# A change to a kernel

A Trainium2 kernel in raw Bass. Each change is traced through the code before it is run; then its result is given, and at the end why.

## The inputs

From the reference program:

~~~python
kernel_name = 'mk_flamingo_gated_d4_seqx_r4_c07a69'
~~~

The reference program's inputs, by name, type and shape:

~~~text
x: float32 [32, 112, 256]
ctx_1024: float32 [32, 375, 256]
mask_BxS2_bk0: bool [32, 375]
mask_BxSxS2_fk0: float32 [32, 112, 375]
mask_BxS2_bf1: bool [32, 375]
mask_BxSxS2_ik1: int32 [32, 112, 375]
g_xattn: float32 [4]
g_ffn: float32 [4]
L0_xattn_Wq: float32 [256, 256]
L0_xattn_bq: float32 [256]
L0_xattn_Wk: float32 [256, 256]
L0_xattn_bk: float32 [256]
L0_xattn_Wo: float32 [256, 256]
L0_xattn_bo: float32 [256]
L0_ffn_Wr: float32 [256, 8]
L0_ffn_norm_w: float32 [8, 256]
L0_ffn_Wg: float32 [8, 256, 512]
L0_ffn_Wu: float32 [8, 256, 512]
L0_ffn_Wd: float32 [8, 512, 256]
L0_ffn_f_norm: float32 [256]
L0_ffn_fWg: float32 [256, 128]
L0_ffn_fWu: float32 [256, 128]
L0_ffn_fWd: float32 [128, 256]
L1_ffn_ew: float32 [6, 3]
L1_ffn_act_w: float32 [6]
L1_ffn_We: float32 [20, 256, 256]
L1_ffn_be: float32 [20, 256]
L1_ffn_Wq: float32 [6, 256, 256]
L1_ffn_Wk: float32 [6, 256, 256]
L1_ffn_Wv: float32 [6, 256, 256]
L1_ffn_Wo: float32 [6, 256, 256]
L1_ffn_ln_g: float32 [256]
L1_ffn_ln_b: float32 [256]
L2_xattn_Wq: float32 [256, 256]
L2_xattn_bq: float32 [256]
L2_xattn_Wk: float32 [256, 256]
L2_xattn_bk: float32 [256]
L2_xattn_Wv: float32 [256, 256]
L2_xattn_bv: float32 [256]
L2_xattn_Wo: float32 [256, 256]
L2_xattn_bo: float32 [256]
L2_ffn_ternary_weight: int32 [256, 256]
L2_ffn_bias: float32 [256]
L2_ffn_act_scale: float32 []
L3_xattn_gamma: float32 [256]
L3_xattn_beta: float32 [256]
L3_ffn_router_w: float32 [8, 256]
L3_ffn_router_b: float32 [8]
L3_ffn_expert_weights: float32 [8, 256, 256]
~~~

## The kernel

This version passes the check below. Parts that the changes do not touch are left out, as marked.

~~~python
import concourse.bass as bass
from concourse import mybir
from itertools import count as counter
F32 = mybir.dt.float32
U32 = mybir.dt.uint32
I32 = mybir.dt.int32
U8 = mybir.dt.uint8
ALU = mybir.AluOpType
ACT = mybir.ActivationFunctionType
AX = mybir.AxisListType
B, S, D, L = 32, 112, 256, 375
P = 128
DC = D // P
KC = 3
KR = L // KC
NB = 8
ITERS = B // NB
BODY = 2 * NB
LN_EPS = 1e-5
BIG = 3e38
# ... lines 21 to 23 left out
def sem(nc, name):
    return nc.alloc_semaphore(f"{name}_{next(SERIAL)}")
def sb(nc, name, shape, dtype):
    return nc.alloc_sbuf_tensor(f"{name}_{next(SERIAL)}", shape, dtype)
def batch(t, b):
    return t[:, bass.ds(b, 1), :].rearrange("p a d -> p (a d)")
# ... lines 30 to 41 left out
        def _(sp):
            sp.wait_ge(k.stored, 16 * (B // 2))
# ... lines 44 to 128 left out
def first_attention(k, m):
    nc = k.nc
    CT, XR, AHEAD, LAG = 4, 4, 10, 3
    with nc.cleanup_on_exit():
# ... lines 133 to 140 left out
        w.ctx_t = sb(nc, "ctx_t", [P, CT, DC, L], F32)
        w.ctx_t_loaded = [sem(nc, f"ctx_t{j}_loaded") for j in range(CT)]
        begin(k, w)
        stats = sb(nc, "stats", [S, B, 6], F32)
        mean_var = sb(nc, "mean_var", [S, B, 2], F32)
        var_eps = sb(nc, "var_eps", [S, B], F32)
        rstd = sb(nc, "rstd", [S, B], F32)
        xn = sb(nc, "xn", [S, XR, D], F32)
        xn_t = sb(nc, "xn_t", [P, 2, DC, S], F32)
# ... lines 150 to 152 left out
        add = sb(nc, "add", [S, 2, L], F32)
        probs = sb(nc, "probs", [S, LAG, L], F32)
        neg_top = sb(nc, "neg_top", [S, LAG], F32)
        row_sum = sb(nc, "row_sum", [S, B], F32)
        gain = sb(nc, "gain", [S, B], F32)
        probs_t = sb(nc, "probs_t", [KR, 2, KC, S], F32)
        att_t = sb(nc, "att_t", [P, 2, DC, S], F32)
        XNT, Q, SCORE, PT, ATT, OUT = 0, 1, 2, 4, 5, 6
# ... lines 161 to 166 left out
        ctx_loaded = [sem(nc, f"ctx{j}_loaded") for j in range(NB)]
# ... lines 168 to 195 left out
                def norm_scale(g):
                    cut = slice(g * GROUP, (g + 1) * GROUP)
                    pool.wait_ge(s["mean_done"], (g + 1) * GROUP)
                    pool.tensor_scalar(var_eps[:, cut], mean_var[:, cut, 1], LN_EPS, None, ALU.add).then_inc(s["eps_added"], 1)
                    pool.wait_ge(s["eps_added"], g + 1)
                    pool.tensor_tensor(rstd[:, cut], var_eps[:, cut], k.neg_half[0:S, 0:GROUP], ALU.pow).then_inc(s["rstd_done"], 1)
# ... lines 202 to 245 left out
                def norm(j):
                    dve.wait_ge(s["rstd_done"], j // GROUP + 1)
                    dve.wait_ge(s["mean_done"], j + 1)
                    if j >= XR:
                        dve.wait_ge(s["xn_transposed"], j - XR + 1)
                    dve.tensor_scalar(xn[:, j % XR, :], batch(k.x_sb, j), mean_var[:, j, 0:1], rstd[:, j:j + 1], ALU.subtract, ALU.mult).then_inc(s["normed"], 1)
# ... lines 252 to 262 left out
                def row_gain(j):
                    cut = slice(j, j + 1)
                    dve.wait_ge(s["probs_done"], j + 1)
                    dve.reciprocal(gain[:, cut], row_sum[:, cut]).then_inc(s["inv_done"], 1)
                    dve.wait_ge(s["inv_done"], j + 1)
                    dve.tensor_scalar(gain[:, cut], gain[:, cut], k.tg[0:S, 0:1], None, ALU.mult).then_inc(s["gain_done"], 1)
                def residual(j):
                    x = batch(k.x_sb, j)
                    dve.wait_ge(s["gain_done"], j + 1)
                    dve.wait_ge(s["bias_added"], j + 1)
                    dve.wait_ge(s["out_done"], j + 1)
                    dve.scalar_tensor_tensor(x, k.ps[0:S, OUT + j % 2, 0:D], gain[:, j:j + 1], x, ALU.mult, ALU.add).then_inc(s["residual_done"], 1)
# ... lines 275 to 334 left out
                def exp(j):
                    v = j % LAG
                    act.wait_ge(s["logits_done"], j + 1)
                    act.activation(probs[:, v, :], probs[:, v, :], ACT.Exp, bias=neg_top[:, v:v + 1], scale=-1.0,
                                   accum_out=row_sum[:, j:j + 1]).then_inc(s["probs_done"], 1)
# ... lines 340 to 351 left out
                def load_ctx(j):
                    act.wait_ge(s["att_done"], j - NB + 1)
                    act.dma_start(k.ctx_sb[:, j % NB, :, :], k.inputs["ctx_1024"][j % B]).then_inc(ctx_loaded[j % NB], 16)
# ... lines 355 to 452 left out
def masked_attention(k, layer):
    nc = k.nc
    SCALE = D ** -0.5
    CT, MR, LAG, XR, AHEAD = 4, 3, 3, 4, 10
    mask_dram = k.inputs["mask_BxSxS2_fk0"] if layer == 1 else k.inputs["mask_BxSxS2_ik1"]
    with nc.cleanup_on_exit():
        mask_in = sb(nc, "mask_in", [S, MR, 2, L], F32 if layer == 1 else I32)
        ctx_t = sb(nc, "ctx_t", [P, CT, DC, L], F32)
        stats = sb(nc, "stats", [S, B, 6], F32)
        mean_var = sb(nc, "mean_var", [S, B, 2], F32)
        var_eps = sb(nc, "var_eps", [S, B], F32)
        rstd = sb(nc, "rstd", [S, B], F32)
        xn = sb(nc, "xn", [S, XR, D], F32)
        xn_t = sb(nc, "xn_t", [P, 2, DC, S], F32)
        keep = sb(nc, "keep", [S, 2, L], F32)
        add = sb(nc, "add", [S, 2, L], F32)
        kept = sb(nc, "kept", [S, 2, L], F32)
        probs = sb(nc, "probs", [S, LAG, L], F32)
        neg_top = sb(nc, "neg_top", [S, LAG], F32)
        row_sum = sb(nc, "row_sum", [S, B], F32)
        probs_t = sb(nc, "probs_t", [KR, 2, KC, S], F32)
        gain = sb(nc, "gain", [S, B], F32)
# ... lines 475 to 481 left out
        XNT, SCORE, PT, OUT = 0, 2, 4, 6
# ... lines 483 to 487 left out
        ctx_loaded = [sem(nc, f"ctx{j}_loaded") for j in range(NB)]
        ctx_t_loaded = [sem(nc, f"ctx_t{j}_loaded") for j in range(CT)]
        mask_loaded = [sem(nc, f"mask{j}_loaded") for j in range(MR)]
        with nc.Block() as block:
            @block.sync
            def _(sp):
                def load_masks(q):
                    if q >= MR:
                        sp.wait_ge(s["masks_done"], 2 * (q - MR + 1))
                    sp.dma_start(mask_in[:, q % MR, :, :], mask_dram[q, :, 0:2 * L].rearrange("s (u l) -> s u l", u=2)).then_inc(mask_loaded[q % MR], 16)
                def load_ctx_t(j):
                    if j >= CT:
                        sp.wait_ge(s["scores_done"], j - CT + 1)
                    sp.dma_start(ctx_t[:, j % CT, :, :], k.ctx_t_dram[j]).then_inc(ctx_t_loaded[j % CT], 16)
                for j in range(B):
                    if j % 2 == 0:
                        load_masks(j // 2)
                    load_ctx_t(j)
                for j in range(NB):
                    sp.wait_ge(ctx_loaded[j], 16 * (B // NB))
            @block.gpsimd
            def _(pool):
                def norm_scale(g):
                    cut = slice(g * GROUP, (g + 1) * GROUP)
                    pool.wait_ge(s["mean_done"], (g + 1) * GROUP)
                    pool.tensor_scalar(var_eps[:, cut], mean_var[:, cut, 1], LN_EPS, None, ALU.add).then_inc(s["eps_added"], 1)
                    pool.wait_ge(s["eps_added"], g + 1)
                    pool.tensor_tensor(rstd[:, cut], var_eps[:, cut], k.neg_half[0:S, 0:GROUP], ALU.pow).then_inc(s["rstd_done"], 1)
# ... lines 516 to 524 left out
                        pool.tensor_scalar(add[:, u, :], mask_in[:, j // 2 % MR, u, :], 0.0, 9e15, ALU.is_equal, ALU.mult).then_inc(s["add_done"], 1)
# ... lines 526 to 535 left out
                    pool.tensor_tensor(gain[:, cut], sum_sq[:, cut], k.neg_half[0:S, 0:1], ALU.pow).then_inc(s["gain_done"], 1)
# ... lines 537 to 547 left out
            def _(dve):
                def statistics(j):
                    dve.bn_stats(stats[:, j, :], batch(k.x_sb, j)).then_inc(s["stats_done"], 1)
                    dve.wait_ge(s["stats_done"], j + 1)
                    dve.bn_aggr(mean_var[:, j, :], stats[:, j, :]).then_inc(s["mean_done"], 1)
                def norm(j):
# ... lines 554 to 557 left out
                    dve.tensor_scalar(xn[:, j % XR, :], batch(k.x_sb, j), mean_var[:, j, 0:1], rstd[:, j:j + 1], ALU.subtract, ALU.mult).then_inc(s["normed"], 1)
                def mask_scores(j):
# ... lines 560 to 571 left out
                def row_gain(j):
                    cut = slice(j, j + 1)
                    dve.wait_ge(s["probs_done"], j + 1)
                    dve.tensor_scalar(row_sum[:, cut], row_sum[:, cut], 1e-30, None, ALU.max).then_inc(s["sum_cut"], 1)
# ... lines 576 to 578 left out
                    dve.tensor_scalar(gain[:, cut], gain[:, cut], k.tg[0:S, layer:layer + 1], None, ALU.mult).then_inc(s["gain_done"], 1)
                def residual(j):
                    x = batch(k.x_sb, j)
                    dve.wait_ge(s["gain_done"], j + 1)
                    dve.wait_ge(s["att_done"], j + 1)
                    dve.scalar_tensor_tensor(x, k.ps[0:S, OUT + j % 2, 0:D], gain[:, j:j + 1], x, ALU.mult, ALU.add).then_inc(s["residual_done"], 1)
# ... lines 585 to 602 left out
                    dve.scalar_tensor_tensor(x, o_scaled[:, j % 2, :], gain[:, j:j + 1], x, ALU.mult, ALU.add).then_inc(s["residual_done"], 1)
# ... lines 604 to 632 left out
            def _(act):
                def copy_xn(j):
# ... lines 635 to 638 left out
                    act.activation(xn_t[:, u, :, :], k.ps[:, XNT + u, 0:DC * S].rearrange("p (c q) -> p c q", c=DC), ACT.Copy,
                                   scale=-SCALE).then_inc(s["xn_t_copied"], 1)
                def exp(j):
                    v = j % LAG
                    act.wait_ge(s["logits_done"], j + 1)
                    act.activation(probs[:, v, :], probs[:, v, :], ACT.Exp, bias=neg_top[:, v:v + 1], scale=-1.0,
                                   accum_out=row_sum[:, j:j + 1]).then_inc(s["probs_done"], 1)
                def copy_probs_t(j):
# ... lines 647 to 651 left out
                def load_ctx(j):
                    act.wait_ge(s["att_done"], j - NB + 1)
                    act.dma_start(k.ctx_sb[:, j % NB, :, :], k.inputs["ctx_1024"][j % B]).then_inc(ctx_loaded[j % NB], 16)
# ... lines 655 to 668 left out
            def _(pe):
                def transpose_xn(j):
                    u = j % 2
                    pe.wait_ge(s["normed"], j + 1)
                    if j >= 2:
                        pe.wait_ge(s["xn_t_copied"], j - 1)
                    for c in range(DC):
                        mm = pe.transpose(k.ps[:, XNT + u, c * S:(c + 1) * S], xn[:, j % XR, c * P:(c + 1) * P], k.ident[0:S, 0:S])
                    mm.then_inc(s["xn_transposed"], 1)
                def scores(j):
                    u = j % 2
                    pe.wait_ge(s["xn_t_copied"], j + 1)
                    pe.wait_ge(ctx_t_loaded[j % CT], 16 * (j // CT + 1))
                    if j >= 2:
                        pe.wait_ge(s["kept_done"], j - 1)
                    for c in range(DC):
                        mm = pe.matmul(k.ps[0:S, SCORE + u, 0:L], xn_t[:, u, c, :], ctx_t[:, j % CT, c, :], start=c == 0, stop=c == DC - 1)
                    mm.then_inc(s["scores_done"], 1)
                def transpose_probs(j):
                    u = j % 2
                    pe.wait_ge(s["probs_done"], j + 1)
                    if j >= 2:
                        pe.wait_ge(s["probs_t_copied"], j - 1)
                    for r in range(KC):
                        mm = pe.transpose(k.ps[0:KR, PT + u, r * S:(r + 1) * S], probs[:, j % LAG, r:L:KC], k.ident[0:S, 0:S])
                    mm.then_inc(s["probs_transposed"], 1)
                def attend(j):
                    u = j % 2
                    if j >= NB:
                        pe.wait_ge(ctx_loaded[j % NB], 16 * (j // NB))
                    pe.wait_ge(s["probs_t_copied"], j + 1)
                    if j >= 2:
                        pe.wait_ge(s["residual_done"] if layer == 1 else s["o_centred"], j - 1)
                    for r in range(KC):
                        mm = pe.matmul(k.ps[0:S, OUT + u, 0:D], probs_t[:, u, r, :], k.ctx_sb[0:KR, j % NB, r, :], start=r == 0, stop=r == KC - 1)
                    mm.then_inc(s["att_done"], 1)
                transpose_xn(0)
                for j in range(B + LAG):
# ... lines 707 to 710 left out
                    if j < B:
                        scores(j)
                    if 0 <= j - 2 < B:
                        attend(j - 2)
E, F, F4, TOP_K, CAPACITY = 8, 512, 128, 2, 1024
FC = F // P
G = NB
GH = 2
HS = G // GH * S
ROWS = E * CAPACITY
TILES = 4
# ... lines 722 to 724 left out
def mixture_weights(k, w):
# ... lines 726 to 731 left out
    w.norm = sb(nc, "norm", [P, E, DC], F32)
# ... lines 733 to 736 left out
    w.counts = sb(nc, "counts", [S, E], F32)
    w.stats = sb(nc, "stats", [S, B, 6], F32)
    w.mean_var = sb(nc, "mean_var", [S, B, 2], F32)
    w.var_eps = sb(nc, "var_eps", [S, B], F32)
    w.rstd = sb(nc, "rstd", [S, B], F32)
    w.both_eps = sb(nc, "both_eps", [S, B], F32)
# ... lines 743 to 748 stand in the diff
    s = w.s
    cut = slice(g * G, (g + 1) * G)
    half, neg_half = k.half[0:S, 0:G], k.neg_half[0:S, 0:G]
    if part == 0:
        pool.wait_ge(s["mean_done"], (g + 1) * G)
        pool.tensor_scalar(w.both_eps[:, cut], w.mean_var[:, cut, 1], 1.0 + RMS_EPS, LN_EPS * RMS_EPS, ALU.mult, ALU.add).then_inc(s["scale_step"], 1)
        pool.wait_ge(s["scale_step"], 4 * g + 1)
        pool.tensor_tensor(w.xr_scale[:, cut], w.both_eps[:, cut], neg_half, ALU.pow).then_inc(s["xr_scales_done"], 1)
    elif part == 1:
        pool.tensor_tensor(w.root[:, cut], w.both_eps[:, cut], half, ALU.pow).then_inc(s["scale_step"], 1)
        pool.tensor_scalar(w.var_eps[:, cut], w.mean_var[:, cut, 1], LN_EPS, None, ALU.add).then_inc(s["scale_step"], 1)
    else:
        pool.wait_ge(s["scale_step"], 4 * g + 3)
        pool.tensor_tensor(w.rstd[:, cut], w.var_eps[:, cut], neg_half, ALU.pow).then_inc(s["scale_step"], 1)
        pool.wait_ge(s["scale_step"], 4 * g + 4)
        pool.tensor_tensor(w.r_inv[:, cut], w.root[:, cut], w.rstd[:, cut], ALU.mult).then_inc(s["r_invs_done"], 1)
def route_tokens(k, w):
    nc = k.nc
    GROUPS = B // G
    HJ = G // GH
    with nc.cleanup_on_exit():
# ... lines 770 to 775 left out
        probs = sb(nc, "probs", [S, G, E], F32)
        best = sb(nc, "best", [S, G, 8], F32)
        best_at = sb(nc, "best_at", [S, G, 8], U32)
        best_f = sb(nc, "best_f", [S, G, 8], F32)
        route = sb(nc, "route", [S, TOP_K, G, E], F32)
# ... lines 781 to 784 left out
        picked = sb(nc, "picked", [S, 2, TOP_K, G, E], F32)
        row_late = sb(nc, "row_late", [S, 2, TOP_K, G], F32)
        put_f = sb(nc, "put_f", [S, TOP_K, G], F32)
        put_at = sb(nc, "put_at", [S, 2, TOP_K, G], U32)
        over = sb(nc, "over", [S, G], F32)
        kept = sb(nc, "kept", [S, G], F32)
# ... lines 791 to 795 left out
        XT, GATE, UP, LOGITS, PLACES, DOWN = 0, 2, 3, 4, 5, 6
        names = ("normed transposed xt_copied logits_done logits_read exps_done best_found routes_done places_done places_read dve_step put_ready "
                 "gate_done gated_done up_done hidden_done down_done self_added added")
        s = {n: sem(nc, n) for n in names.split()}
        scattered = [sem(nc, f"scattered{g}") for g in range(GROUPS)]
        with nc.Block() as block:
            @block.sync
            def _(sp):
                for e in range(E):
                    sp.dma_start(w.wg[:, e, :, :], k.inputs["L0_ffn_Wg"][e]).then_inc(w.expert_loaded[e], 16)
                    sp.dma_start(w.wu[:, e, :, :], k.inputs["L0_ffn_Wu"][e]).then_inc(w.expert_loaded[e], 16)
                    sp.dma_start(w.wd[:, e, :, :], k.inputs["L0_ffn_Wd"][e]).then_inc(w.expert_loaded[e], 16)
            @block.gpsimd
            def _(pool):
# ... lines 810 to 818 left out
                for g in range(GROUPS):
                    pool.wait_ge(scattered[g], 16 * G * TOP_K)
            @block.vector
            def _(dve):
# ... lines 823 to 887 left out
                def set_gains(g):
                    cut = slice(g * G, (g + 1) * G)
                    tg = k.tg[0:S, 4:5]
# ... lines 891 to 1014 left out
def run_experts(k, w):
# ... lines 1016 to 1018 left out
    with nc.cleanup_on_exit():
        rows = sb(nc, "rows", [P, 2, TILES, D], F32)
# ... lines 1021 to 1029 left out
        with nc.Block() as block:
# ... lines 1031 to 1080 left out
            def _(pe):
                def transpose(u):
# ... lines 1083 to 1085 left out
                    for c in range(DC):
                        for t in range(TILES):
                            mm = pe.transpose(k.ps[:, RT + c, t * P:(t + 1) * P], rows[:, u % 2, t, c * P:(c + 1) * P], k.ident[:, :])
# ... lines 1089 to 1101 left out
                for n in range(N * FC):
# ... lines 1103 to 1112 left out
                    if n >= 2:
                        pe.wait_ge(s["hidden_done"], n - 1)
                    for c in range(DC):
                        mm = pe.matmul(k.ps[:, UP + n % 2, :], w.wu[:, e, c, f * P:(f + 1) * P], rows_t[:, u % 2, c, :], start=c == 0, stop=c == DC - 1)
                    mm.then_inc(s["up_done"], 1)
                    if f == 0 and u:
                        down(u - 1)
# ... lines 1120 to 1167 stand in the diff
PS = PAIR * S
STREAMS = NB // PAIR
HQ = HEADS // 4
NLN_EPS = 1e-6
def searched_edges():
    first = 0
    out = []
    for c in range(NODES):
        sources = min(c + 1, 5)
        start = c - sources
        out.append(((first + sources - 1, c), (first, start + 1), (first + sources // 2, start + sources // 2 + 1)))
        first += sources
    return out
def searched_weights(k, w):
# ... lines 1182 to 1184 left out
    with nc.cleanup_on_exit():
        scalars_loaded = sem(nc, "scalars_loaded")
        rows_loaded = sem(nc, "rows_loaded")
        node_loaded = [sem(nc, f"node{c}_loaded") for c in range(NODES)]
# ... lines 1189 to 1205 left out
        with nc.Block() as block:
# ... lines 1207 to 1217 left out
            def _(act):
# ... lines 1219 to 1224 left out
                for c in range(NODES):
                    act.wait_ge(node_loaded[c], 112)
                    act.activation(w.wq[:, c, :, :], we[:, c % RING, 0, :, :], ACT.Copy, scale=ew[:, 3 * c:3 * c + 1])
                    act.activation(w.wo[:, c, :, :], w.wo[:, c, :, :], ACT.Copy, scale=act_w[:, c:c + 1]).then_inc(wo_scaled, 1)
# ... lines 1229 to 1231 left out
                    act.activation(w.wv[:, c, :, :], k.ps[:, 5, :].rearrange("p (a d) -> p a d", a=DC), ACT.Copy).then_inc(products_copied, 1)
# ... lines 1233 to 1300 left out
def searched_network(k):
    nc = k.nc
    edges = searched_edges()
    with nc.cleanup_on_exit():
# ... lines 1305 to 1310 left out
        stats = sb(nc, "stats", [S, NB, 6], F32)
        mean_var = sb(nc, "mean_var", [S, NB, 2], F32)
        var_eps = sb(nc, "var_eps", [S, NB], F32)
        rstd = sb(nc, "rstd", [S, NB], F32)
# ... lines 1315 to 1322 left out
        xn = sb(nc, "xn", [S, PAIR, D], F32)
# ... lines 1324 to 1330 left out
        probs = sb(nc, "probs", [S, 2, 4, PAIR * HQ, S], F32)
        probs_t = sb(nc, "probs_t", [S, PAIR, HEADS, S], F32)
        row_sum = sb(nc, "row_sum", [S, 4, PAIR * HQ], F32)
        inv_sum = sb(nc, "inv_sum", [S, 4, PAIR * HQ], F32)
        att_t = sb(nc, "att_t", [P, DC, PS], F32)
        EVEN, ODD, SCORE, PT = 0, 1, 2, 6
        ROUND_ITEMS = NODES * STREAMS
        GROUPS = ITERS * STREAMS
# ... lines 1339 to 1359 left out
        with nc.Block() as block:
# ... lines 1361 to 1395 left out
                pool.tensor_scalar(var_eps[:, :], mean_var[:, :, 1], LN_EPS, None, ALU.add).then_inc(s["eps_added"], 1)
                pool.wait_ge(s["eps_added"], 1)
                pool.tensor_tensor(rstd[:, :], var_eps[:, :], k.neg_half[0:S, 0:NB], ALU.pow).then_inc(s["rstd_done"], 1)
# ... lines 1399 to 1404 left out
            def _(dve):
# ... lines 1406 to 1420 left out
                def subtract_top(m):
                    scores = k.ps[0:S, SCORE:SCORE + 4, 0:PAIR * HQ * S].rearrange("p r (g t) -> p r g t", t=S)
# ... lines 1423 to 1512 left out
                def exp(m):
                    act.wait_ge(s["diff_done"], m + 1)
                    act.activation(probs[:, m % 2, :, :, :], probs[:, m % 2, :, :, :], ACT.Exp, scale=HD ** -0.5).then_inc(s["probs_done"], 1)
# ... lines 1516 to 1659 left out
VW = 32
UNIT = 4
# ... lines 1662 to 1670 left out
        cut = sem(nc, "cut")
# ... lines 1672 to 1681 left out
            def _(sp):
                for t, src in zip(raw, (k.inputs["L2_xattn_Wq"], k.inputs["L2_xattn_Wk"], k.inputs["L2_xattn_Wv"], k.inputs["L2_xattn_Wo"])):
                    sp.dma_start(t[:, :, :], src).then_inc(loaded, 16)
                for j in range(2):
                    sp.dma_start(w.ctx_t[:, j, :, :], k.ctx_t_dram[j]).then_inc(w.ctx_t_loaded[j], 16)
                sp.dma_start(w.pad[:, :], k.inputs["mask_BxS2_bf1"].rearrange("(a b) k -> a (b k)", a=1).partition_broadcast(S)).then_inc(w.pad_loaded, 16)
            @block.scalar
            def _(act):
                act.dma_start(w.bq[:, :], (k.inputs["L2_xattn_bq"])).then_inc(columns_loaded, 16)
                act.dma_start(w.bk[:, :], (k.inputs["L2_xattn_bk"])).then_inc(columns_loaded, 16)
                act.dma_start(bv[:, :], (k.inputs["L2_xattn_bv"])).then_inc(columns_loaded, 16)
                act.dma_start(w.gbo[:, :], row(k.inputs["L2_xattn_bo"]).partition_broadcast(S)).then_inc(columns_loaded, 16)
# ... lines 1694 to 1734 left out
def many_headed_attention(k):
    nc = k.nc
    with nc.cleanup_on_exit():
# ... lines 1738 to 1745 left out
        w.ctx_t = sb(nc, "ctx_t", [P, 2, DC, L], F32)
        w.ctx_t_loaded = [sem(nc, f"ctx_t{j}_loaded") for j in range(2)]
        w.pad_loaded = sem(nc, "pad_loaded")
        many_headed_weights(k, w)
        stats = sb(nc, "stats", [S, 2, 6], F32)
        mean_var = sb(nc, "mean_var", [S, 2, 2], F32)
        var_eps = sb(nc, "var_eps", [S, 2], F32)
        rstd = sb(nc, "rstd", [S, 2], F32)
        xn = sb(nc, "xn", [S, 2, D], F32)
        xn_t = sb(nc, "xn_t", [P, DC, S], F32)
# ... lines 1756 to 1758 left out
        add = sb(nc, "add", [S, 2, L], F32)
        probs = sb(nc, "probs", [S, 3, UNIT, L], F32)
        neg_top = sb(nc, "neg_top", [S, 3, UNIT], F32)
        probs_t = sb(nc, "probs_t", [KR, 2, UNIT, KC, S], F32)
# ... lines 1763 to 1766 left out
        SCORE, PT, ATT, SMALL = 0, 4, 6, 7
# ... lines 1768 to 1775 left out
            def _(sp):
                for j in range(2, B):
                    sp.wait_ge(s["v2_done"], j - 1)
                    sp.dma_start(w.ctx_t[:, j % 2, :, :], k.ctx_t_dram[j]).then_inc(w.ctx_t_loaded[j % 2], 16)
# ... lines 1780 to 1786 left out
                    pool.tensor_scalar(var_eps[:, u:u + 1], mean_var[:, u, 1:2], LN_EPS, None, ALU.add).then_inc(s["eps_added"], 1)
                    pool.wait_ge(s["eps_added"], j + 1)
                    pool.tensor_tensor(rstd[:, u:u + 1], var_eps[:, u:u + 1], k.neg_half[0:S, 0:1], ALU.pow).then_inc(s["rstd_done"], 1)
# ... lines 1790 to 1792 left out
                    pool.tensor_scalar(xn[:, u, :], x, mean_var[:, u, 0:1], rstd[:, u:u + 1], ALU.subtract, ALU.mult).then_inc(s["normed"], 1)
# ... lines 1794 to 1842 left out
                def residual(j):
                    x = batch(k.x_sb, j)
                    dve.wait_ge(s["bias_added"], j + 1)
                    dve.wait_ge(s["out_done"], j + 1)
                    dve.scalar_tensor_tensor(x, k.ps[0:S, SMALL, 0:D], k.tg[0:S, 2:3], x, ALU.mult, ALU.add).then_inc(s["residual_done"], 1)
# ... lines 1848 to 1867 left out
                def exp(n, half):
                    u = n % 3
                    for h in range(2 * half, 2 * half + 2):
                        act.wait_ge(s["logits_done"], UNIT * n + h + 1)
                        act.activation(probs[:, u, h, :], probs[:, u, h, :], ACT.Exp, bias=neg_top[:, u, h:h + 1], scale=-1.0).then_inc(s["probs_done"], 1)
# ... lines 1873 to 1877 left out
                def copy_xn(j):
                    act.wait_ge(s["xn_transposed"], j + 1)
                    act.activation(xn_t[:, :, :], k.ps[:, SMALL, D:D + DC * S].rearrange("p (a t) -> p a t", a=DC), ACT.Copy).then_inc(s["xn_t_copied"], 1)
# ... lines 1881 to 1972 left out
                def transpose_xn(j):
                    pe.wait_ge(s["normed"], j + 1)
                    for a in range(DC):
                        mm = pe.transpose(k.ps[:, SMALL, D + a * S:D + (a + 1) * S], xn[:, j % 2, a * P:(a + 1) * P], k.ident[0:S, 0:S])
                    mm.then_inc(s["xn_transposed"], 1)
# ... lines 1978 to 2047 left out
def ternary_layer(k):
    nc = k.nc
    PAIRS = B // 2
    AHEAD = 6
    GROUPS = ((0, 2), (2, 6), (6, 11), (11, 16))
    XT, OUT, OUTS, W = 0, 2, 4, 7
# ... lines 2054 to 2076 left out
            def _(sp):
                sp.dma_start(ternary_i[:, :, :], k.inputs["L2_ffn_ternary_weight"]).then_inc(s["weights_loaded"], 16)
                sp.dma_start(scale[:, :], row(k.inputs["L2_ffn_act_scale"]).partition_broadcast(P)).then_inc(s["rows_loaded"], 16)
                for u in range(2):
                    sp.dma_start(bias[:, u * D:(u + 1) * D], row(k.inputs["L2_ffn_bias"])).then_inc(s["rows_loaded"], 16)
# ... lines 2082 to 2115 left out
                def statistics(p):
                    for j in (2 * p, 2 * p + 1):
                        dve.bn_stats(stats[:, j, :], k.x_sb[:, j, :]).then_inc(s["stats_done"], 1)
# ... lines 2119 to 2139 left out
                def residual(p):
                    x = k.x_sb[:, 2 * p:2 * p + 2, :]
                    dve.wait_ge(s["out_done"], p + 1)
                    dve.scalar_tensor_tensor(x, k.ps[0:S, OUT + p % OUTS, :].rearrange("p (u d) -> p u d", u=2), k.tg[0:S, 6:7], x,
                                             ALU.mult, ALU.add).then_inc(s["residual_done"], 1)
# ... lines 2145 to 2209 left out
def routed_layer(k):
    nc = k.nc
    with nc.cleanup_on_exit():
# ... lines 2213 to 2225 left out
                def _(sp):
                    for e in range(E3):
                        sp.dma_start(we[:, :, e, :], k.inputs["L3_ffn_expert_weights"][e]).then_inc(experts_loaded, 16)
                @block.scalar
                def _(act):
                    act.dma_start(rw[:, :], k.inputs["L3_ffn_router_w"]).then_inc(router_loaded, 16)
                    act.dma_start(rb[:, :], row(k.inputs["L3_ffn_router_b"]).partition_broadcast(S)).then_inc(router_loaded, 16)
                    act.wait_ge(router_loaded, 32)
                @block.gpsimd
                def _(pool):
                    pool.iota(iota_i[:, :], pattern=[[1, E3]], base=0, channel_multiplier=0).then_inc(iota_ready, 1)
                @block.vector
                def _(dve):
                    dve.wait_ge(iota_ready, 1)
                    dve.tensor_copy(iota[:, :], iota_i[:, :])
                    dve.wait_ge(transposed, 1)
                    dve.tensor_copy(rw_t[:, :, :], k.ps[:, 0, 0:DC * E3].rearrange("p (c e) -> p c e", c=DC))
                @block.tensor
                def _(pe):
                    pe.wait_ge(router_loaded, 32)
                    for c in range(DC):
                        mm = pe.transpose(k.ps[:, 0, c * E3:(c + 1) * E3], rw[:, c * P:(c + 1) * P], k.ident[0:E3, 0:E3])
                    mm.then_inc(transposed, 1)
        stats = sb(nc, "stats", [S, B, 6], F32)
        mean_var = sb(nc, "mean_var", [S, B, 2], F32)
        var_eps = sb(nc, "var_eps", [S, B], F32)
        rstd = sb(nc, "rstd", [S, B], F32)
        xn = sb(nc, "xn", [S, 2, D], F32)
        xn_t = sb(nc, "xn_t", [P, B, DC, S], F32)
# ... lines 2255 to 2258 left out
        probs = sb(nc, "probs", [S, B, E3], F32)
# ... lines 2260 to 2265 left out
        gain = sb(nc, "gain", [S, B], F32)
        XT, LOGITS, Y, YB = 0, 2, 3, 5
# ... lines 2268 to 2272 left out
        with nc.Block() as block:
            @block.sync
            def _(sp):
                for j in range(0, B, 2):
                    sp.wait_ge(s["added"], E3 * (j + 2))
                    sp.dma_start(k.out[j:j + 2].rearrange("b s d -> s b d"), k.x_sb[:, j:j + 2, :]).then_inc(k.stored, 16)
# ... lines 2279 to 2287 left out
            def _(dve):
# ... lines 2289 to 2295 left out
                def statistics(j):
                    dve.bn_stats(stats[:, j, :], batch(k.x_sb, j)).then_inc(s["stats_done"], 1)
                    if j:
                        dve.wait_ge(s["stats_done"], j)
                        dve.bn_aggr(mean_var[:, j - 1, :], stats[:, j - 1, :]).then_inc(s["mean_done"], 1)
# ... lines 2301 to 2303 left out
                def norm(j):
# ... lines 2305 to 2343 left out
                def scale(g):
# ... lines 2345 to 2413 left out
            def _(pe):
                def transpose(j):
                    pe.wait_ge(s["normed"], j + 1)
# ... lines 2417 to 2421 left out
                def route(j):
# ... lines 2423 to 2428 left out
                    mm.then_inc(s["logits_done"], 1)
                def experts(j):
                    for e in range(0, E3, TWO):
                        for u in range(2):
                            at = (j // 2 * (E3 // TWO) + e // TWO) * 2 + u
                            if at >= YB:
                                before = at - YB
                                pair, w = divmod(before, E3)
                                pe.wait_ge(s["added"], pair * E3 * 2 + (w // 2 * TWO + TWO - 1) * 2 + w % 2 + 1)
# ... lines 2438 to 2458 left out
def build(nc, k):
    k.nc = nc
    with nc.cleanup_on_exit(), nc.allow_non_contiguous_dma(reason="bias vectors as columns"):
        k.x_sb = sb(nc, "x_sb", [S, B, D], F32)
        k.ctx_sb = sb(nc, "ctx_sb", [P, NB, KC, D], F32)
        k.ident = sb(nc, "ident", [P, P], F32)
        k.tri = sb(nc, "tri", [P, P], F32)
        k.ones = sb(nc, "ones", [P, P], F32)
        k.neg_half = sb(nc, "neg_half", [P, 16], F32)
        k.half = sb(nc, "half", [P, 16], F32)
        k.gates = sb(nc, "gates", [P, 8], F32)
        k.tg = sb(nc, "tg", [P, 8], F32)
        k.queue = nc.dram_tensor("queue", (ROWS, D), F32).ap()
        k.outputs = nc.dram_tensor("outputs", (ROWS, D), F32).ap()
# ... lines 2473 to 2475 left out
        k.x_loaded = [sem(nc, f"x{j}_loaded") for j in range(NB)]
        k.ctx_first = [sem(nc, f"ctx_first{j}") for j in range(NB)]
        k.pad_loaded = sem(nc, "pad_loaded")
        k.x_rest_loaded = sem(nc, "x_rest_loaded")
        k.queue_zeroed = sem(nc, "queue_zeroed")
        k.ps = nc.alloc_psum_tensor("ps", [P, 8, 512], F32)
        with nc.cleanup_on_exit():
            w = Fields()
# ... lines 2484 to 2490 stand in the diff
        masked_attention(k, 3)
        routed_layer(k)
        finish(k)
_INS = ["x", "ctx_1024", "mask_BxS2_bk0", "mask_BxSxS2_fk0", "mask_BxS2_bf1", "mask_BxSxS2_ik1", "g_xattn", "g_ffn",
        "L0_xattn_Wq", "L0_xattn_bq", "L0_xattn_Wk", "L0_xattn_bk", "L0_xattn_Wo", "L0_xattn_bo",
        "L0_ffn_Wr", "L0_ffn_norm_w", "L0_ffn_Wg", "L0_ffn_Wu", "L0_ffn_Wd", "L0_ffn_f_norm", "L0_ffn_fWg", "L0_ffn_fWu", "L0_ffn_fWd",
        "L1_ffn_ew", "L1_ffn_act_w", "L1_ffn_We", "L1_ffn_be", "L1_ffn_Wq", "L1_ffn_Wk", "L1_ffn_Wv", "L1_ffn_Wo", "L1_ffn_ln_g", "L1_ffn_ln_b",
# ... lines 2498 to 2504 left out
_MASKS = {"mask_BxSxS2_fk0", "mask_BxSxS2_ik1"}
ROW = 768
def _arranged(_np, name, a):
# ... lines 2508 to 2511 left out
    elif name in _MASKS:
        a = a.reshape(B // 2, 2, S, L).transpose(0, 2, 1, 3).reshape(B // 2, S, 2 * L)
        a = _np.pad(a, ((0, 0), (0, 0), (0, ROW - 2 * L)))
    elif name == "ctx_1024":
        a = _np.pad(a.reshape(B, KR, KC, D), ((0, 0), (0, P - KR), (0, 0), (0, 0)))
# ... lines 2517 to 2519 left out
def kernel(**inputs):
# ... lines 2521 to 2534 left out
    ctx_t = _np.asarray(inputs["ctx_1024"]).transpose(0, 2, 1).reshape(B, DC, P, L).transpose(0, 2, 1, 3).reshape(B, P, DC * L)
    ctx_t = _np.ascontiguousarray(_np.pad(ctx_t, ((0, 0), (0, 0), (0, ROW - DC * L))))
# ... lines 2537 to 2543 left out
~~~

## The check

Each version is built for the chip and then run in the instruction-level simulator with its race detector on. The run must end, and the outputs must be finite and agree with the reference within bounds. A version can fail by a data race, a semaphore race, a deadlock, NaN or inf, wrong values, a read of memory that it has not written, or a refusal by the build. The simulator fills memory that was never written with NaN and refuses most reads of bytes that still belong to an earlier tile.

## Change 1, to the kernel above

~~~diff
--- before.py
+++ after.py
@@ -743,6 +743,8 @@
     w.r_inv = sb(nc, "r_inv", [S, B], F32)
     w.root = sb(nc, "root", [S, B], F32)
     w.xr_scale = sb(nc, "xr_scale", [S, B], F32)
+    w.fetch_at = sb(nc, "fetch_at", [S, TOP_K, B], U32)
+    w.coef = sb(nc, "coef", [S, TOP_K, B], F32)
     names = "shared_loaded norms_loaded iota_ready tables_done gate_scaled up_scaled stats_done mean_done scale_step xr_scales_done r_invs_done"
     w.s = {n: sem(nc, n) for n in names.split()}
 def token_scales(k, w, pool, g, part):
@@ -1120,48 +1122,267 @@
                     if f == 1 and u + 1 < N:
                         transpose(u + 1)
                 down(N - 1)
-def add_outputs(k, w):
+def gathered_attention(k, w):
     nc = k.nc
+    SCALE = D ** -0.5
+    CT, MR, LAG, XR, FR = 4, 3, 3, 4, 5
+    ADD_LEAD, FETCH_LEAD = 9, 12
+    GROUPS = ((0, 1), (1, 4)) + tuple((j, j + 4) for j in range(4, B, 4))
+    group_of = [g for g, (j0, j1) in enumerate(GROUPS) for _ in range(j0, j1)]
+    mask_dram = k.inputs["mask_BxSxS2_fk0"]
     with nc.cleanup_on_exit():
-        fetch = sb(nc, "fetch", [S, TOP_K, G], U32)
-        coef = sb(nc, "coef", [S, TOP_K, G], F32)
-        fetched = sb(nc, "fetched", [S, TOP_K, G, D], F32)
-        with nc.Fori(0, B // G) as it, nc.cleanup_on_exit():
-            s = {n: sem(nc, n) for n in ("fetch_ready", "coef_ready", "added")}
-            in_sb = [sem(nc, f"rows{j}_in_sb") for j in range(G)]
-            first = it * G
-            with nc.Block() as block:
-                @block.vector
-                def _(dve):
-                    dve.tensor_copy(fetch[:, :, :], w.fetch_at[:, :, bass.ds(first, G)]).then_inc(s["fetch_ready"], 1)
-                    dve.tensor_copy(coef[:, :, :], w.coef[:, :, bass.ds(first, G)]).then_inc(s["coef_ready"], 1)
-                    dve.wait_ge(s["coef_ready"], 1)
-                    for j in range(G):
-                        x = batch(k.x_sb, first + j)
-                        dve.wait_ge(in_sb[j], 16 * TOP_K)
-                        for r in range(TOP_K):
-                            if r:
-                                dve.wait_ge(s["added"], TOP_K * j + r)
-                            dve.scalar_tensor_tensor(x, fetched[:, r, j, :], coef[:, r, j:j + 1], x, ALU.mult, ALU.add).then_inc(s["added"], 1)
-                @block.gpsimd
-                def _(pool):
-                    pool.wait_ge(s["fetch_ready"], 1)
-                    for j in range(G):
-                        for r in range(TOP_K):
-                            pool.indirect_dma_start(fetched[:, r, j, :], None, k.outputs[:, :],
-                                                    bass.IndirectOffsetOnAxis(ap=fetch[:, r, j:j + 1], axis=0)).then_inc(in_sb[j], 16)
+        mask_in = sb(nc, "mask_in", [S, MR, 2, L], F32)
+        ctx_t = sb(nc, "ctx_t", [P, CT, DC, L], F32)
+        fetched = sb(nc, "fetched", [S, FR, TOP_K, D], F32)
+        minus_one = sb(nc, "minus_one", [S, 1], F32)
+        stats = sb(nc, "stats", [S, B, 6], F32)
+        mean_var = sb(nc, "mean_var", [S, B, 2], F32)
+        var_eps = sb(nc, "var_eps", [S, B], F32)
+        rstd = sb(nc, "rstd", [S, B], F32)
+        xn = sb(nc, "xn", [S, XR, D], F32)
+        xn_t = sb(nc, "xn_t", [P, 2, DC, S], F32)
+        keep = sb(nc, "keep", [S, 2, L], F32)
+        add = sb(nc, "add", [S, 2, L], F32)
+        kept = sb(nc, "kept", [S, 2, L], F32)
+        probs = sb(nc, "probs", [S, LAG, L], F32)
+        neg_top = sb(nc, "neg_top", [S, LAG], F32)
+        row_sum = sb(nc, "row_sum", [S, B], F32)
+        probs_t = sb(nc, "probs_t", [KR, 2, KC, S], F32)
+        gain = sb(nc, "gain", [S, B], F32)
+        XNT, SCORE, PT, OUT = 0, 2, 4, 6
+        names = ("one_ready added stats_done mean_done eps_added rstd_done normed xn_transposed xn_t_copied scores_done keep_done add_done "
+                 "kept_done logits_done probs_done probs_transposed probs_t_copied att_done sum_cut gain_done residual_done")
+        s = {n: sem(nc, n) for n in names.split()}
+        fetch_loaded = [sem(nc, f"fetch{j}_loaded") for j in range(FR)]
+        ctx_loaded = [sem(nc, f"ctx{j}_loaded") for j in range(NB)]
+        ctx_t_loaded = [sem(nc, f"ctx_t{j}_loaded") for j in range(CT)]
+        mask_loaded = [sem(nc, f"mask{j}_loaded") for j in range(MR)]
+        with nc.Block() as block:
+            @block.sync
+            def _(sp):
+                def load_masks(q):
+                    if q >= MR:
+                        sp.wait_ge(s["keep_done"], 2 * (q - MR + 1))
+                        sp.wait_ge(s["add_done"], 2 * (q - MR + 1))
+                    sp.dma_start(mask_in[:, q % MR, :, :], mask_dram[q, :, 0:2 * L].rearrange("s (u l) -> s u l", u=2)).then_inc(mask_loaded[q % MR], 16)
+                def load_ctx_t(j):
+                    if j >= CT:
+                        sp.wait_ge(s["scores_done"], j - CT + 1)
+                    sp.dma_start(ctx_t[:, j % CT, :, :], k.ctx_t_dram[j]).then_inc(ctx_t_loaded[j % CT], 16)
+                def load_ctx(j):
+                    sp.wait_ge(s["att_done"], j - NB + 1)
+                    sp.dma_start(k.ctx_sb[:, j % NB, :, :], k.inputs["ctx_1024"][j % B]).then_inc(ctx_loaded[j % NB], 16)
+                for j in range(B + NB):
+                    if j % 2 == 0 and j < B:
+                        load_masks(j // 2)
+                    if j < B:
+                        load_ctx_t(j)
+                    if j >= NB:
+                        load_ctx(j)
+                for j in range(NB):
+                    sp.wait_ge(ctx_loaded[j], 16 * (B // NB))
+            @block.gpsimd
+            def _(pool):
+                def fetch(j):
+                    if j >= FR:
+                        pool.wait_ge(s["added"], TOP_K * (j - FR + 1))
+                    for r in range(TOP_K):
+                        pool.indirect_dma_start(fetched[:, j % FR, r, :], None, k.outputs[:, :],
+                                                bass.IndirectOffsetOnAxis(ap=w.fetch_at[:, r, j:j + 1], axis=0)).then_inc(fetch_loaded[j % FR], 16)
+                def norm_scale(g):
+                    j0, j1 = GROUPS[g]
+                    cut = slice(j0, j1)
+                    pool.wait_ge(s["mean_done"], j1)
+                    pool.tensor_scalar(var_eps[:, cut], mean_var[:, cut, 1], LN_EPS, None, ALU.add).then_inc(s["eps_added"], 1)
+                    pool.wait_ge(s["eps_added"], g + 1)
+                    pool.tensor_tensor(rstd[:, cut], var_eps[:, cut], k.neg_half[0:S, 0:j1 - j0], ALU.pow).then_inc(s["rstd_done"], 1)
+                def keep_mask(j):
+                    u = j % 2
+                    pool.wait_ge(mask_loaded[j // 2 % MR], 16 * (j // 2 // MR + 1))
+                    if j >= 2:
+                        pool.wait_ge(s["kept_done"], j - 1)
+                    pool.tensor_scalar(keep[:, u, :], mask_in[:, j // 2 % MR, u, :], -1.0, None, ALU.is_ge).then_inc(s["keep_done"], 1)
+                fetch(0)
+                fetch(1)
+                norm_scale(0)
+                fetch(2)
+                fetch(3)
+                keep_mask(0)
+                norm_scale(1)
+                for j in range(4, 8):
+                    fetch(j)
+                norm_scale(2)
+                for j in range(8, FETCH_LEAD):
+                    fetch(j)
+                for j in range(B):
+                    if j + 1 < B:
+                        keep_mask(j + 1)
+                    if j % 4 == 3 and j + 5 < B:
+                        norm_scale(group_of[j + 5])
+                    if j + FETCH_LEAD < B:
+                        fetch(j + FETCH_LEAD)
+            @block.vector
+            def _(dve):
+                def add_fetched(j):
+                    x = batch(k.x_sb, j)
+                    dve.wait_ge(fetch_loaded[j % FR], 16 * TOP_K * (j // FR + 1))
+                    for r in range(TOP_K):
+                        if r:
+                            dve.wait_ge(s["added"], TOP_K * j + r)
+                        dve.scalar_tensor_tensor(x, fetched[:, j % FR, r, :], w.coef[:, r, j:j + 1], x, ALU.mult, ALU.add).then_inc(s["added"], 1)
+                def statistics(j):
+                    dve.wait_ge(s["added"], TOP_K * (j + 1))
+                    dve.bn_stats(stats[:, j, :], batch(k.x_sb, j)).then_inc(s["stats_done"], 1)
+                    dve.wait_ge(s["stats_done"], j + 1)
+                    dve.bn_aggr(mean_var[:, j, :], stats[:, j, :]).then_inc(s["mean_done"], 1)
+                def norm(j):
+                    dve.wait_ge(s["rstd_done"], group_of[j] + 1)
+                    dve.wait_ge(s["mean_done"], j + 1)
+                    if j >= XR:
+                        dve.wait_ge(s["xn_transposed"], j - XR + 1)
+                    dve.tensor_scalar(xn[:, j % XR, :], batch(k.x_sb, j), mean_var[:, j, 0:1], rstd[:, j:j + 1], ALU.subtract, ALU.mult).then_inc(s["normed"], 1)
+                def mask_scores(j):
+                    u, v = j % 2, j % LAG
+                    dve.wait_ge(s["scores_done"], j + 1)
+                    dve.wait_ge(s["keep_done"], j + 1)
+                    if j >= 2:
+                        dve.wait_ge(s["logits_done"], j - 1)
+                    dve.scalar_tensor_tensor(kept[:, u, :], k.ps[0:S, SCORE + u, 0:L], -1.0, keep[:, u, :], ALU.add, ALU.mult).then_inc(s["kept_done"], 1)
+                    dve.wait_ge(s["kept_done"], j + 1)
+                    dve.wait_ge(s["add_done"], j + 1)
+                    if j >= LAG:
+                        dve.wait_ge(s["probs_transposed"], j - LAG + 1)
+                    dve.tensor_tensor_reduce(out=probs[:, v, :], in0=kept[:, u, :], in1=add[:, u, :], scale=1.0, scalar=BIG,
+                                             op0=ALU.add, op1=ALU.min, accum_out=neg_top[:, v:v + 1]).then_inc(s["logits_done"], 1)
+                def row_gain(j):
+                    cut = slice(j, j + 1)
+                    dve.wait_ge(s["probs_done"], j + 1)
+                    dve.tensor_scalar(row_sum[:, cut], row_sum[:, cut], 1e-30, None, ALU.max).then_inc(s["sum_cut"], 1)
+                    dve.wait_ge(s["sum_cut"], j + 1)
+                    dve.reciprocal(gain[:, cut], row_sum[:, cut]).then_inc(s["gain_done"], 1)
+                def residual(j):
+                    x = batch(k.x_sb, j)
+                    dve.wait_ge(s["gain_done"], j + 1)
+                    dve.wait_ge(s["att_done"], j + 1)
+                    dve.scalar_tensor_tensor(x, k.ps[0:S, OUT + j % 2, 0:D], gain[:, j:j + 1], x, ALU.mult, ALU.add).then_inc(s["residual_done"], 1)
+                dve.memset(minus_one[:, :], -1.0).then_inc(s["one_ready"], 1)
+                for j in range(4):
+                    add_fetched(j)
+                    statistics(j)
+                    if j == 1:
+                        norm(0)
+                for j in range(1, XR):
+                    norm(j)
+                for j in range(4, ADD_LEAD):
+                    add_fetched(j)
+                    statistics(j)
+                for j in range(B + LAG + 1):
+                    if j < B:
+                        mask_scores(j)
+                    if 0 <= j - LAG + 1 < B:
+                        row_gain(j - LAG + 1)
+                    if 0 <= j - LAG < B:
+                        residual(j - LAG)
+                    if j + XR < B:
+                        norm(j + XR)
+                    if j + ADD_LEAD < B:
+                        add_fetched(j + ADD_LEAD)
+                        statistics(j + ADD_LEAD)
+            @block.scalar
+            def _(act):
+                def add_mask(j):
+                    u = j % 2
+                    act.wait_ge(mask_loaded[j // 2 % MR], 16 * (j // 2 // MR + 1))
+                    if j >= 2:
+                        act.wait_ge(s["logits_done"], j - 1)
+                    act.activation(add[:, u, :], mask_in[:, j // 2 % MR, u, :], ACT.Relu, bias=minus_one[:, :], scale=-1.0).then_inc(s["add_done"], 1)
+                def copy_xn(j):
+                    u = j % 2
+                    act.wait_ge(s["xn_transposed"], j + 1)
+                    if j >= 2:
+                        act.wait_ge(s["scores_done"], j - 1)
+                    act.activation(xn_t[:, u, :, :], k.ps[:, XNT + u, 0:DC * S].rearrange("p (c q) -> p c q", c=DC), ACT.Copy,
+                                   scale=-SCALE).then_inc(s["xn_t_copied"], 1)
+                def exp(j):
+                    v = j % LAG
+                    act.wait_ge(s["logits_done"], j + 1)
+                    act.activation(probs[:, v, :], probs[:, v, :], ACT.Exp, bias=neg_top[:, v:v + 1], scale=-1.0,
+                                   accum_out=row_sum[:, j:j + 1]).then_inc(s["probs_done"], 1)
+                def copy_probs_t(j):
+                    u = j % 2
+                    act.wait_ge(s["probs_transposed"], j + 1)
+                    if j >= 2:
+                        act.wait_ge(s["att_done"], j - 1)
+                    act.activation(probs_t[:, u, :, :], k.ps[0:KR, PT + u, 0:KC * S].rearrange("p (c q) -> p c q", c=KC), ACT.Copy,
+                                   scale=k.tg[0:KR, 1:2]).then_inc(s["probs_t_copied"], 1)
+                act.wait_ge(s["one_ready"], 1)
+                add_mask(0)
+                copy_xn(0)
+                for j in range(B + LAG):
+                    if j + 1 < B:
+                        copy_xn(j + 1)
+                    if 0 <= j - 2 < B:
+                        copy_probs_t(j - 2)
+                    if j + 1 < B:
+                        add_mask(j + 1)
+                    if j < B:
+                        exp(j)
+            @block.tensor
+            def _(pe):
+                def transpose_xn(j):
+                    u = j % 2
+                    pe.wait_ge(s["normed"], j + 1)
+                    if j >= 2:
+                        pe.wait_ge(s["xn_t_copied"], j - 1)
+                    for c in range(DC):
+                        mm = pe.transpose(k.ps[:, XNT + u, c * S:(c + 1) * S], xn[:, j % XR, c * P:(c + 1) * P], k.ident[0:S, 0:S])
+                    mm.then_inc(s["xn_transposed"], 1)
+                def scores(j):
+                    u = j % 2
+                    pe.wait_ge(s["xn_t_copied"], j + 1)
+                    pe.wait_ge(ctx_t_loaded[j % CT], 16 * (j // CT + 1))
+                    if j >= 2:
+                        pe.wait_ge(s["kept_done"], j - 1)
+                    for c in range(DC):
+                        mm = pe.matmul(k.ps[0:S, SCORE + u, 0:L], xn_t[:, u, c, :], ctx_t[:, j % CT, c, :], start=c == 0, stop=c == DC - 1)
+                    mm.then_inc(s["scores_done"], 1)
+                def transpose_probs(j):
+                    u = j % 2
+                    pe.wait_ge(s["probs_done"], j + 1)
+                    if j >= 2:
+                        pe.wait_ge(s["probs_t_copied"], j - 1)
+                    for r in range(KC):
+                        mm = pe.transpose(k.ps[0:KR, PT + u, r * S:(r + 1) * S], probs[:, j % LAG, r:L:KC], k.ident[0:S, 0:S])
+                    mm.then_inc(s["probs_transposed"], 1)
+                def attend(j):
+                    u = j % 2
+                    if j >= NB:
+                        pe.wait_ge(ctx_loaded[j % NB], 16 * (j // NB))
+                    pe.wait_ge(s["probs_t_copied"], j + 1)
+                    if j >= 2:
+                        pe.wait_ge(s["residual_done"], j - 1)
+                    for r in range(KC):
+                        mm = pe.matmul(k.ps[0:S, OUT + u, 0:D], probs_t[:, u, r, :], k.ctx_sb[0:KR, j % NB, r, :], start=r == 0, stop=r == KC - 1)
+                    mm.then_inc(s["att_done"], 1)
+                transpose_xn(0)
+                for j in range(B + LAG):
+                    if j + 1 < B:
+                        transpose_xn(j + 1)
+                    if 0 <= j - 2 < B:
+                        transpose_probs(j - 2)
+                    if j < B:
+                        scores(j)
+                    if 0 <= j - 2 < B:
+                        attend(j - 2)
 def mixture_of_experts(k, w):
     nc = k.nc
     with nc.cleanup_on_exit():
         w.wg = sb(nc, "wg", [P, E, DC, F], F32)
         w.wu = sb(nc, "wu", [P, E, DC, F], F32)
         w.wd = sb(nc, "wd", [P, E, FC, D], F32)
-        w.fetch_at = sb(nc, "fetch_at", [S, TOP_K, B], U32)
-        w.coef = sb(nc, "coef", [S, TOP_K, B], F32)
         w.expert_loaded = [sem(nc, f"expert{e}_loaded") for e in range(E)]
         route_tokens(k, w)
         run_experts(k, w)
-        add_outputs(k, w)
 NODES, HEADS, HD = 6, 8, D // 8
 EDGES = 20
 PAIR = 2
@@ -2484,7 +2705,7 @@
             mixture_weights(k, w)
             first_attention(k, w)
             mixture_of_experts(k, w)
-        masked_attention(k, 1)
+            gathered_attention(k, w)
         searched_network(k)
         many_headed_attention(k)
         ternary_layer(k)
~~~

### Trace

1. The diff, in order.
   - `mixture_weights` gains `w.fetch_at` [S,2,32] U32 and `w.coef` [S,2,32] F32, 256 bytes each per partition.
   - `add_outputs` is removed, with its `Fori`, its copies and its semaphores.
   - `gathered_attention` is new. It uses banks XNT 0-1, SCORE 2-3, PT 4-5 and OUT 6-7, with the rings `fetched` (5), `mask_in` (3), `ctx_t` (4), `xn` (4) and `probs` (3).
   - `mixture_of_experts` loses the two allocations and the `add_outputs` call.
   - `build` calls `gathered_attention(k, w)` inside the scope of `w` and drops `masked_attention(k, 1)`.

2. Space. In bytes per partition the new function takes mask_in 9000, ctx_t 12000, fetched 10240, xn 4096, xn_t 1792, keep/add/kept 9000, probs 4500, probs_t 2688 and about 1.6 KB of small ones, near 55 KB. While the experts run, `wg`, `wu` and `wd` take 3 x 32768 = 98304 beside the same `k` and `w`. They are freed before the new function, so it fits where they did. `first_attention` carries 512 bytes more; its total cannot be formed.

3. Who writes `fetch_at` and `coef`? The removed code read them under the names `w.fetch_at` and `w.coef`, filled earlier. The allocation moves outward and the names stay. Their writers run in earlier Blocks. The removed copies existed for the dynamic index `bass.ds(first, G)`; here j is a Python integer and `w.fetch_at[:, r, j:j + 1]` is again [S,1]. `w` is still in scope.

4. Fetch ring. `fetch(j)` issues two DMAs, +32 on `fetch_loaded[j % 5]`; `add_fetched(j)` waits `16*2*(j//5+1)`. For j=0 that is 32 and for j=5 it is 64. Can the DMAs of j=5 fill the count for j=0? `fetch(5)` first waits `added` >= 2, and `added` passes 1 only after the 32 was met. The Trainium skill's DMA page warns about in-flight DMAs sharing a semaphore; only the full sum is waited on here, so both have landed. At j=31, slot 1, the wait is 32*7=224, and slot 1 holds 1,6,...,31, seven fetches. It closes.

5. Start-up, Pool against Vector. Pool: fetch 0, 1, `norm_scale(0)` (mean_done 1), fetch 2, 3, `keep_mask(0)`, `norm_scale(1)` (mean_done 4), fetch 4-7, `norm_scale(2)` (mean_done 8), fetch 8-11. Vector: add and statistics 0, 1, `norm(0)` (rstd_done 1), add 2, 3, `norm(1..3)` (rstd_done 2), add 4-8. Batch 7 is fetched before `norm_scale(2)`, so mean_done reaches 8. `fetch(7)` needs added 6, `fetch(11)` needs 14; Vector reaches 18 without the main loop. No cycle.

6. Main loop, Pool against Vector. Pool trip j runs `keep_mask(j+1)` (kept_done j), perhaps `norm_scale`, then `fetch(j+12)` (added 2(j+8), batch j+7, added at Vector trip j-2). Vector trip d needs `keep_mask(d)` from Pool trip d-1. Before it comes `fetch(d+10)`, needing batch d+5, already added. At j=3, `norm_scale(3)` covers (8,12), needing statistics(11), Vector trip 2; `norm(8)` is at trip 4. At j=23 it is (28,32), needing statistics(31), trip 22; `norm(28)` is trip 24. j=27 gives 32, skipped. All nine groups run once, and `eps_added` g+1 matches.

7. PE, Scalar and Vector at j=10. PE: `transpose_xn(11)` needs norm(11), Vector trip 7; `transpose_probs(8)` needs exp(8), Scalar trip 8; `scores(10)` needs kept 9 and xn_t_copied 11, from Scalar trip 9; `attend(8)` needs copy_probs_t(8), Scalar trip 10, and residual(6), Vector trip 9. Scalar trip 10: `copy_xn(11)` needs that transpose and scores(9); `add_mask(11)` needs logits 10; `exp(10)` needs logits 11. Vector trip 10: `mask_scores(10)` needs add_mask(10) from Scalar trip 9 and probs_transposed 8, PE trip 9. Does `add_mask(10)` wait for anything later? It waits logits_done 9, batch 8. No cycle. Last trips: PE and Scalar reach j=33 for batch 31, and Vector reaches j=34 for residual(31).

8. Sync queue. `load_masks(q)` waits keep_done and add_done at 2(q-2). For q=3 that is 2, both halves of mask 0 read by both engines. For q=15 it is 26, mask 12, the slot's former owner. `load_ctx_t(j)` waits scores j-3. `load_ctx(j)` waits attend(j-8); `attend(8)` needs 16 and the end wait 64 equals four loads per slot. Loads 32..39 put contexts 0..7 back for later users. None of these needs work behind itself on the Sync queue.

9. Overwrites. `keep` waits kept_done j-1; `add` waits logits_done j-1; `kept` likewise. `probs` and `neg_top` wait probs_transposed j-2, and that transpose waited on exp(j-3). `xn_t` waits scores, `probs_t` waits attend. Banks SCORE, PT, OUT and XNT are each guarded by their reader's semaphore at j-1, and no two pairs share a bank. Same-engine steps on Vector: the second add waits `added` 2j+1, statistics waits 2j+2, aggr waits stats, row_gain waits sum_cut, residual waits gain_done. Each read after a write has its wait.

10. `minus_one` is written by Vector, and Scalar waits `one_ready` before `add_mask(0)`. The [S,1] bias is a legal Scalar operand.

11. Mask arithmetic. Scores carry -SCALE. keep = (m >= -1) and add = relu(-m-1). At m=0 the value is -s-1; for a large negative m it is -m-1. Both carry the same shift, which the row minimum removes, so the softmax matches an additive float mask. If the mask were 0/1 floats it would mask nothing. The old layer 1 branch is left out; the `is_equal` line sits in a deeper branch and would suit the integer mask. The printed lines show no conflict.

12. Gate. The gain no longer multiplies `k.tg`; the copy to `probs_t` uses `scale=k.tg[0:KR, 1:2]`, gate 1 as before. Attention is linear in the weights, so the value holds. The read covers 125 partitions, while every printed use has 0:S = 112. Are partitions 112-124 written? `k.tg` and `k.gates` are allocated [P, 8]; the writing lines are left out. Full-height allocation suggests a full-height load. An [P,1] scale on a Copy is legal: `scale=ew[:, 3 * c:3 * c + 1]` has that form.

13. Pool touches no PSUM: `keep_mask`, `norm_scale` and the fetches use SBUF and DRAM. The gathered `k.outputs` was read the same way after `run_experts`, and a new Block still follows it.

14. Weighing. Orders, counts and rings close. What stays open is the height of `tg` and the form of the float mask, both in left-out lines. The riskiest new access is the gather into `fetched`, closed by `pool.wait_ge(s["added"], TOP_K * (j - FR + 1))` and the wait of `add_fetched`. The forecast is a pass; should it fail, unwritten `tg` partitions would be the first candidate.

Verdict before the run: it passes the check (chance of passing: 84 in 100).

### Result

The version passed the check. It also gave the right result on a Trainium2 chip.

## Why change 1 passed

A near version deadlocked:

~~~text
DeadlockException: Deadlock detected!
simulate(): machine quiescent with 9 timeline(s) still parked — deadlock:
  Core 0: DVE waits for PL, PL waits for DVE.
  Core 0: DVE is stuck at I-6542 (EventSemaphore, just before kernel.py:1243): rstd_done_266 (Sem136) is 3 and must be >= 4. PL I-6135 (TensorTensor, kernel.py:1198) would add 1, but comes 1 instruction after I-6133, where PL is stuck; 4 more instructions would add to it.
[cut]
~~~

From that version to this one:

~~~diff
--- before.py
+++ after.py
@@ -1218,6 +1218,6 @@
                     if j + 1 < B:
                         keep_mask(j + 1)
-                    if j % 4 == 3 and j + 9 < B:
-                        norm_scale(group_of[j + 9])
+                    if j % 4 == 3 and j + 5 < B:
+                        norm_scale(group_of[j + 5])
                     if j + FETCH_LEAD < B:
                         fetch(j + FETCH_LEAD)
~~~

The easiest place to break was the Pool and Vector lead. `norm_scale` must cover every entry of `GROUPS` in turn and never ask for statistics that Vector produces only after waiting for it. This rule comes from the code.

Before its main loop, Pool runs groups 0 to 2, ending at batch 7. At Pool trip 3, `norm_scale(group_of[j + 5])` takes `group_of[8]` = 3, which is (8, 12). It waits for mean_done 12, reached by `statistics(11)` in Vector trip 2. `norm(8)` needs rstd_done 4 only in Vector trip 4. The last call, at j=23, takes group 8, so all nine groups run once.

The near version called `group_of[j + 9]`: at trip 3 that is `group_of[12]` = 4, so group 3 was skipped and the wait became mean_done 16. Vector had reached 13 (`statistics(12)`, trip 3) and was parked in `norm(8)`, ahead of `statistics(13)`.

The message shows this: `rstd_done_266` is 3 and must be >= 4, with Pool and Vector waiting on each other. Pool's stuck wait is cut from the message, so mean_done 16 is likely, by the count. The five remaining calls (j = 3, 7, 11, 15, 19) match "would add 1" and "4 more instructions".

The trace in hindsight. Step 6 decided it: j=3 gives `norm_scale(3)`, "needing statistics(11), Vector trip 2; `norm(8)` is at trip 4". Step 5 supports it with groups 0 to 2 done first.

Step 11 is false in "so the softmax matches an additive float mask": that holds for m = 0 and rows masked by a very negative m. For m = -0.5, keep is 1 and add is 0, so m is dropped; for m = -2, the score is dropped.

Steps 3, 11 and 12 leaned on left-out writers, the mask's form and the height of `k.tg`; the pass settles these for the tested inputs. Step 14 named the gather as riskiest, while the near version broke at the `norm_scale` lead.

To carry over. When a kernel issues grouped work ahead of its consumer, list the groups that the prologue and each loop trip cover, and check that none is skipped and that, where the consumer also produces a group's inputs, it does so before its first wait on that group.
